# A change to a kernel

A Trainium2 kernel in raw Bass. Each change is traced through the code before it is run; then its result is given, and at the end why.

## The inputs

From the reference program:

~~~python
kernel_name = 'mk_perceiver_d1_seqx_r8_58e566'
~~~

The reference program's inputs, by name, type and shape:

~~~text
x: float32 [32, 64, 256]
ctx_2048: float32 [32, 1601, 256]
L0_xattn_wq: float32 [256, 256]
L0_xattn_bq: float32 [256]
L0_xattn_wkv: float32 [512, 256]
L0_xattn_bkv: float32 [512]
L0_xattn_wp: float32 [256, 256]
L0_xattn_bp: float32 [256]
L0_attn_x_proj_w: float32 [160, 256]
L0_attn_dt_proj_w: float32 [256, 128]
L0_attn_dt_proj_b: float32 [256]
L0_attn_A_log: float32 [256, 16]
L0_attn_D_param: float32 [256]
L0_ffn_gate_w: float32 [64, 256]
L0_ffn_w_gate: float32 [64, 96, 256]
L0_ffn_w_up: float32 [64, 96, 256]
L0_ffn_w_down: float32 [64, 256, 96]
~~~

## The kernel

This version passes the check below. Parts that the changes do not touch are left out, as marked.

~~~python
from contextlib import ExitStack
import numpy as np
import concourse.bass as bass
from concourse import mybir
F32 = mybir.dt.float32
F32R = mybir.dt.float32r
BF16 = mybir.dt.bfloat16
U32 = mybir.dt.uint32
ALU = mybir.AluOpType
ACT = mybir.ActivationFunctionType
AX = mybir.AxisListType
P = 128
B, N, D = 32, 64, 256
M = 1601
H, DH = 16, 16
DT = D // P
TOK = B * N
PAIRS = TOK // P
HG = 8
STRIPS = 4
KT = (M + P - 1) // P
NS, R = 16, 128
E, TOPK, FF = 64, 8, 96
CAP = 2 * TOK * TOPK // E
CT = CAP // P
MAGIC = 12582912.0
EPS = 1e-5
STEPS = 4
SLOTS = STEPS * STRIPS
GROUPS = [range(4 * a, min(4 * a + 4, KT)) for a in range((KT + 3) // 4)]
V_UNITS = [[t for t in (2 * u, 2 * u + 1) if t < KT] for u in range((KT + 1) // 2)]
BANKS = 3
QUADS = 4
CK = (M + QUADS - 1) // QUADS
MC = QUADS * CK
LOWEST = -3.0e38
MIX = {(1, 0): ["O3"], (2, 0): ["oqT"], (2, 1): ["proj"], (3, 0): ["ln2T"], (3, 1): ["xp"], (4, 0): ["dt"],
       (5, 0): ["O0"], (9, 0): ["O1"], (10, 0): ["XQ"], (11, 0): ["Q0"], (11, 1): ["Q1"], (13, 0): ["O2", "yT"],
# ... lines 39 to 46 left out
RING = [job for slot in range(SLOTS) for job in slot_jobs(slot)]
# ... lines 48 to 62 left out
def round_of(i):
    if isinstance(i, int):
        return "start" if i < 0 else "first" if i == 0 else "final" if i == PAIRS - 1 else "drain" if i == PAIRS else "middle"
# ... lines 66 to 101 left out
def after(eng, sem, value):
    if isinstance(value, int) and value <= 0:
        return
    eng.wait_ge(sem, value)
class Chain:
    def __init__(self, eng, sem, turn, per, pause=None):
        self.eng, self.sem, self.base, self.per, self.n, self.pause = eng, sem, turn * per, per, 0, pause
    def __call__(self, ins):
        self.n += 1
        ins.then_inc(self.sem, 1)
        self.eng.wait_ge(self.sem, self.base + self.n)
    def carried(self, ins=None):
        if ins is not None:
            self(ins)
        self.n += 1
        self.eng.memset(self.pause, 0.0).then_inc(self.sem, 1)
    def end(self):
        assert self.n == self.per, self.n
def over_pairs(eng, body):
    body(0, True, False, True)
    body(1, True, True, True)
    with eng.Fori(2, PAIRS - 1) as i:
        body(i, True, True, True)
    body(PAIRS - 1, True, True, False)
    body(PAIRS, False, True, False)
def early(i):
    return isinstance(i, int) and i < 2
def mixer_phase(nc, io, dram):
    with ExitStack() as ctx:
        def sb(name, shape, dt=F32):
            return ctx.enter_context(nc.sbuf_tensor("sb_" + name, shape, dt))
        def sem(name):
            return ctx.enter_context(nc.semaphore(name))
        wq4 = sb("wq4", [P, DT, DT * STRIPS, QUADS, 32])
        wpT = sb("wpT", [P, DT, D])
        wkv_in = sb("wkv_in", [P, DT, 2 * D])
        ctx_t = [sb(f"ctx{n}", [P, DT, MC]) for n in range(2)]
        xpT = sb("xpT", [P, DT, R + 2 * NS])
        dpT = sb("dpT", [P, D])
        gateT = sb("gateT", [P, DT, E])
        cols = sb("cols", [P, 2, DT])
        pair_cols = sb("pair_cols", [P, 2, DT * STRIPS])
        bv_row = sb("bv_row", [P, D])
        bp_row = sb("bp_row", [P, D])
        A = sb("A", [P, DT, NS])
        ident = sb("ident", [P, P])
        quarters = sb("quarters", [P, P // 4])
        by_head = sb("by_head", [P, HG])
        headmask = sb("headmask", [P, 2])
# ... lines 151 to 158 stand in the diff
        V = [sb(f"V{n}", [P, KT, D]) for n in range(2)]
        q_f = sb("q_f", [P, DT * STRIPS, P])
        Q_own = sb("Q_own", [P, STRIPS, 2, N])
# ... lines 162 to 168 left out
        x_q = sb("x_q", [P, D])
# ... lines 170 to 172 left out
        o_tok = sb("o_tok", [P, D])
        oq = o_tok
        x_res = sb("x_res", [P, D])
        x2 = sb("x2", [P, D])
        ln2 = sb("ln2", [P, D])
# ... lines 178 to 186 left out
        u = sb("u", [P, DT, P])
        abar = [sb("abar", [P, NS // 2, P])[:], soft_[:].rearrange("p a h t -> p (a h) t")]
        bx = sb("bx", [P, NS, P])
# ... lines 190 to 196 stand in the diff
        sel = sb("sel", [P, E], BF16)
        slotv = sb("slotv", [P, E])
        base_e = sb("base_e", [P, E])
        top = sb("top", [P, TOPK])
        topi = sb("topi", [P, TOPK], U32)
        topf = sb("topf", [P, 6, TOPK])
        junk = bx[:, 0:4, :].rearrange("p a (b e) -> p (a b) e", e=E)
        sc_idx = sb("sc_idx", [P, TOPK], U32)
        slots_all, scores_all = dram["slots_sb"], dram["scores_sb"]
# ... lines 206 to 209 left out
        consts = sem("consts")
        wq_set = sem("w_set")
# ... lines 212 to 218 stand in the diff
        ring_full = sem("ring_full")
        ring_free = {"act": sem("ring_free_act"), "dve": sem("ring_free_dve")}
# ... lines 221 to 234 left out
        pool_up = sem("pool_up")
        bc_out = sem("bc_out")
# ... lines 237 to 243 stand in the diff
            (wq_rows, io["wq"].rearrange("(k p) i -> p k i", p=P)),
            (wp_rows, io["wp"].rearrange("(k p) i -> p k i", p=P)),
# ... lines 246 to 258 left out
        def strip_of(i, slot):
            return i * SLOTS + slot
        def step_of(i, slot):
            return i * STEPS + slot // STRIPS
        def key_unit(i, slot):
            return slot + STRIPS if slot < 0 else i * SLOTS + slot + STRIPS
        def key_job(i, slot):
            if slot >= STRIPS:
                return i, ("K", slot - STRIPS)
            return i - 1, ("K", slot - STRIPS if round_of(i - 1) == "start" else slot + SLOTS - STRIPS)
        def next_step(slot):
            return divmod((slot // STRIPS + 1) % STEPS, 2)
        def keys_of(i, slot):
            return 1 if slot < 0 else i + 2 if slot >= SLOTS - STRIPS else i + 1
        @block.sync
        def _(sp):
            def x_rows(i):
                return io["x"][bass.ds(i * P, P), :]
            def load_ctx(i, b):
                sp.dma_start(ctx_t[b][:], io["ctxT"][bass.ds(2 * i + b, 1)].rearrange("o (k p) m -> p (o k) m", p=P)).then_inc(ctx_in[b], 16)
            for dst, src in loads:
                sp.dma_start(dst, src).then_inc(w_in, 16)
            sp.dma_start(x_q[:], x_rows(0)).then_inc(x_in, 16)
            for b in range(2):
                load_ctx(0, b)
            def body(i, cur, prev, nxt):
                for slot in range(SLOTS):
                    if slot == 0 and cur and nxt:
                        sp.wait_ge(ring_full, full_at(i - 1, "XQ"))
                        sp.dma_start(x_q[:], x_rows(i + 1)).then_inc(x_in, 16)
                    if slot == 0 and prev:
                        after(sp, dve_up, dve_at(i - 2, "X2"))
                        sp.dma_start(x_res[:], x_rows(i - 1)).then_inc(xr_in, 16)
                    if cur and nxt and slot in (3, 11):
                        sp.wait_ge(ring_full, full_at(i, "K", slot))
                        load_ctx(i + 1, slot // 8)
                    if slot == 3 and prev:
                        sp.wait_ge(ring_free["dve"], free_at(i, "xp"))
                        sp.dma_start(dram["bc"], BCT[:]).then_inc(bc_out, 16)
                        sp.wait_ge(bc_out, i * 16)
                        sp.dma_start(BC[:].rearrange("p n t -> p (n t)"), dram["bc"].rearrange("n t -> (n t)").partition_broadcast(P)).then_inc(bc_in, 16)
# ... lines 300 to 308 stand in the diff
            pool.memset(quarters[:], 0.0).then_inc(consts, 1)
# ... lines 310 to 346 stand in the diff
            def spread_q(i, j):
                b, g = divmod(j, 2)
                turn = i * STEPS + j
                pool.wait_ge(ring_free["dve"], free_at(i - 1, f"Q{g}"))
                after(pool, q_up, turn)
                of_heads = (q_f[:, g * STRIPS:(g + 1) * STRIPS, b * N:(b + 1) * N].unsqueeze(2).to_broadcast([P, STRIPS, 2, N]),
                            headmask[:].unsqueeze(1).unsqueeze(3).to_broadcast([P, STRIPS, 2, N]))
                pool.tensor_tensor(Q_own[:], *of_heads, ALU.mult).then_inc(q_own, 1)
                after(pool, s_done, STRIPS * (turn - 1))
# ... lines 356 to 359 left out
            def scan_input(p, h):
                for half in range(2):
# ... lines 362 to 367 left out
                        pool.wait_ge(dve_up, dve_at(p, "Y0"))
                    pool.tensor_tensor(bx[:, half * (NS // 2):(half + 1) * (NS // 2), :],
# ... lines 370 to 384 stand in the diff
                if cur:
                    spread_q(i, 1)
                if not early(i):
                    scatter(i - 2)
                if prev:
                    pool.wait_ge(dve_up, dve_at(i - 1, "V2"))
                    pool.tensor_tensor(st[:, 9:10], st[:, 8:9], neg_half[:], ALU.pow).then_inc(pool_up, 1)
                if cur and nxt:
                    rstd_q(i + 1)
                if cur:
                    spread_q(i, 2)
                if prev:
                    scan_input(i - 1, 0)
                if cur:
                    spread_q(i, 3)
                if prev:
                    scan_input(i - 1, 1)
                if cur and nxt:
                    spread_q(i + 1, 0)
                if prev:
                    pool.wait_ge(dve_up, dve_at(i - 1, "V3"))
                    pool.tensor_tensor(st[:, 17:18], st[:, 16:17], neg_half[:], ALU.pow).then_inc(pool_up, 1)
            over_pairs(pool, body)
            scatter(PAIRS - 1)
            pool.wait_ge(scattered, 16 * TOPK * PAIRS)
        @block.tensor
        def _(pe):
            def take(i, *job):
                had = held_by(i, *job)
# ... lines 414 to 420 stand in the diff
                    for o in range(DT):
                        ins = pe.transpose(ring[0][:, (k * DT + o) * P:(k * DT + o + 1) * P],
                                           rows[:, o, k * P:(k + 1) * P], ident[:])
# ... lines 424 to 426 left out
            def turn_x(i, pair):
                W = take(i, "XQ")
                pe.wait_ge(lnq_up, pair + 1)
                for k in range(DT):
                    ins = pe.transpose(W[:, k * P:(k + 1) * P], lnq[:, k * P:(k + 1) * P], ident[:])
# ... lines 432 to 459 left out
            def scores(i, slot):
# ... lines 461 to 467 left out
                for n, (q, k) in enumerate(products):
                    for c in range(QUADS):
                        rows = slice(32 * c, 32 * c + 32)
# ... lines 471 to 496 left out
            def turn_o(i, j):
                W = take(i, f"O{j}")
                pe.wait_ge(ot_up, i * SLOTS + (j + 1) % STEPS * STRIPS)
# ... lines 500 to 508 left out
            def rest(i, name):
# ... lines 510 to 545 left out
                if name == "pos":
# ... lines 547 to 549 left out
                    pe.matmul(W[:, E:2 * E], ones[:], sel[:], start=True, stop=True).then_inc(ring_full, 1)
# ... lines 551 to 572 left out
            def body(i, cur, prev, nxt):
                for slot in range(SLOTS):
                    strip = cur if slot else prev
                    v = values_in(slot)
                    if cur:
                        scores(i, slot)
                    if strip:
                        turn(i, slot, 0)
                        turn(i, slot, 1)
                    small(i, slot, 0, cur, prev, nxt)
                    if v and cur and (v[0] or nxt):
                        v_mm(i, *v)
                    if strip:
                        times_v(i, slot, 0)
                        times_v(i, slot, 1)
                    small(i, slot, 1, cur, prev, nxt)
                    if strip:
                        turn(i, slot, 2)
                        turn(i, slot, 3)
                    if cur and (slot < 12 or nxt):
                        k_mm(i, slot)
                    small(i, slot, 2, cur, prev, nxt)
                    if strip:
                        times_v(i, slot, 2)
                        times_v(i, slot, 3)
            over_pairs(pe, body)
        @block.scalar
        def _(act):
# ... lines 601 to 620 left out
            def soft(i, slot, prev):
                act.wait_ge(max_done, strip_of(i, slot) + 1)
                if slot == 0 and prev:
                    act.wait_ge(ring_full, full_at(i - 1, "T", SLOTS - 1, 3))
# ... lines 625 to 644 left out
            def body(i, cur, prev, nxt):
                p = i - 1
                for slot in range(SLOTS):
                    strip = cur if slot else prev
                    if cur if slot > 1 else prev:
                        ot_up_(i, slot, prev)
                    if strip:
                        turned(i, slot, 0)
                        turned(i, slot, 1)
                    if cur:
                        soft(i, slot, prev)
                    if slot == 4 and prev:
                        act.wait_ge(dve_up, dve_at(p, "Z"))
                        act.activation(ez, negz, ACT.Exp).then_inc(act_up, 1)
                    if strip:
                        turned(i, slot, 2)
                    if slot == 4 and prev:
                        act.wait_ge(dve_up, dve_at(p, "EZ"))
                        act.activation(lz, ez1, ACT.Ln).then_inc(act_up, 1)
                    if strip:
                        turned(i, slot, 3)
                    if prev:
                        for part in DECAYS.get(slot, []):
                            decay(p, *part)
                    if cur and (slot < 12 or nxt):
                        k_up(i, slot)
                    if slot == 14 and prev:
                        act.wait_ge(dve_up, dve_at(p, "LOGITS"))
                        act.wait_ge(ring_free["dve"], free_at(i, "logits"))
                        act.activation(pr[:], pr2[:], ACT.Exp, bias=st[:, 24:25], accum_out=st[:, 25:26])\
                           .then_inc(act_up, 1)
            over_pairs(act, body)
        @block.vector
        def _(dve):
# ... lines 679 to 716 left out
            def norm_q(pair):
                link = Chain(dve, dve_q, pair, 9, pause_q[:])
                dve.wait_ge(x_in, 16 * (pair + 1))
# ... lines 720 to 723 left out
            def x_up(i):
                dve.wait_ge(ring_full, full_at(i, "XQ"))
                dve.tensor_copy(xqT[:].rearrange("p k t -> p (k t)"), bank(i, "XQ")[:, 0:D]).then_inc(ring_free["dve"], 1)
            def q_out(i, pair, g):
# ... lines 728 to 730 left out
                dve.scalar_tensor_tensor(
                    q_f[:, own, :], bank(i, f"Q{g}")[:].rearrange("p (s t) -> p s t", s=STRIPS), DH ** -0.5,
                    pair_cols[:, BQ, own].unsqueeze(2).to_broadcast([P, STRIPS, P]), ALU.mult, ALU.add).then_inc(ring_free["dve"], 1)
            def k_low(i, slot):
# ... lines 735 to 737 left out
                dve.scalar_tensor_tensor(K_lo[:, s, 0:CK], bank(i, "K", slot)[:, 0:CK],
                                         pair_cols[:, BK, g * STRIPS + s:g * STRIPS + s + 1],
                                         K_hi[:, s, 0:CK].bitcast(F32), ALU.add, ALU.subtract).then_inc(ring_free["dve"], 1)
            def v_up(i, b, unit):
# ... lines 742 to 745 left out
                dve.tensor_copy(V[b][0:keys_in(tiles[-1]), tiles[0]:tiles[-1] + 1, :].rearrange("p t d -> p (t d)"),
                                bank(i, "V", b, unit)[0:keys_in(tiles[-1]), 0:len(tiles) * D]).then_inc(ring_free["dve"], 1)
# ... lines 748 to 750 left out
            def norm_o(i, j):
# ... lines 752 to 759 left out
                for h in range(2):
                    rows = slice(h * N, (h + 1) * N)
# ... lines 762 to 766 left out
            def copy_out(i, name, dst):
                dve.wait_ge(ring_full, full_at(i, name))
                dve.tensor_copy(dst, bank(i, name)[:, 0:D]).then_inc(ring_free["dve"], 1)
            def states(half):
                return slice(half * (NS // 2), (half + 1) * (NS // 2))
            def scan(p, h, half, link):
# ... lines 773 to 775 left out
                flat = bx[:, states(half), :].rearrange("p n t -> p (n t)")
                dve.tensor_tensor_scan(flat, abar[half].rearrange("p n t -> p (n t)"), flat, 0.0,
                                       ALU.mult, ALU.add).then_inc(dve_up, 1)
            def times_c(p, h, half, link):
                dve.wait_ge(dve_up, dve_at(p, f"S{h}{half}"))
                mine = bx[:, states(half), :]
                link(dve.tensor_tensor(mine, mine, BC[:, NS:2 * NS, :][:, states(half), :], ALU.mult))
            def sum_states(p, h, half, link):
                part = (y, oqT)[half][:, h, :]
                mine = bx[:, states(half), :]
                link(dve.tensor_reduce(part, mine.rearrange("p n t -> p t n"), AX.X, ALU.add))
                if half == 0:
                    dve.scalar_tensor_tensor(part, ln2T[:, h, :], cols[:, DP, h:h + 1], part, ALU.mult, ALU.add)\
                       .then_inc(dve_y, 1)
                else:
                    dve.wait_ge(dve_y, p * DT + h + 1)
                    dve.tensor_tensor(y[:, h, :], y[:, h, :], part, ALU.add).then_inc(dve_up, 1)
            def up(ins):
                ins.then_inc(dve_up, 1)
            def rest_a(i, slot, link):
# ... lines 796 to 798 left out
                if slot == 2:
                    copy_out(i, "oqT", oqT[:].rearrange("p k t -> p (k t)"))
                    dve.wait_ge(xr_in, 16 * i)
                    link(dve.tensor_tensor(x_res[:], x_res[:], bp_row[:], ALU.add))
                if slot == 3:
                    copy_out(i, "ln2T", ln2T[:].rearrange("p k t -> p (k t)"))
                if slot == 4:
                    W = bank(i, "dt")
                    dve.wait_ge(ring_full, full_at(i, "dt"))
                    link(dve.tensor_scalar(z[:, 0, :], W[:, 0:P], cols[:, DTB, 0:1], None, ALU.add))
                    dve.tensor_scalar(z[:, 1, :], W[:, P:2 * P], cols[:, DTB, 1:2], None, ALU.add).then_inc(ring_free["dve"], 1)
# ... lines 810 to 816 stand in the diff
                    up(moments(link, x3[:], 16, 48))
                if slot == 14:
# ... lines 819 to 827 left out
            def rest_b(i, slot, link):
                p = i - 1
                if slot == 1:
                    dve.wait_ge(ring_free["dve"], free_at(i, "O3"))
# ... lines 832 to 838 stand in the diff
                    up(dve.bn_stats(st[:, 40:46], x2[:]))
                    dve.wait_ge(dve_up, dve_at(p, "X2"))
                    link.carried()
                    link(dve.bn_aggr(st[:, 46:48], st[:, 40:46]))
                    up(dve.tensor_scalar(st[:, 8:9], st[:, 47:48], EPS, None, ALU.add))
                    dve.wait_ge(pool_up, pool_at(p, "R2"))
                    up(dve.tensor_scalar(ln2[:], x2[:], st[:, 46:47], st[:, 9:10], ALU.subtract, ALU.mult))
                if slot == 3:
                    after(dve, bc_out, 16 * p)
# ... lines 848 to 851 left out
                if slot == 4:
                    dve.wait_ge(act_up, act_at(p, "EXPZ"))
                    up(dve.tensor_scalar(ez1, ez, 1.0, None, ALU.add))
# ... lines 855 to 858 left out
                    link(dve.scalar_tensor_tensor(dt_[:], z[:], 0.0, negz, ALU.max, ALU.add))
# ... lines 860 to 876 left out
                if slot == 12:
                    times_c(p, 1, 1, link)
# ... lines 879 to 884 stand in the diff
                    up(dve.tensor_reduce(st[:, 24:25], bank(i, "logits")[:, 0:E], AX.X, ALU.max, negate=True))
                    dve.tensor_copy(pr2[:], bank(i, "logits")[:, 0:E]).then_inc(ring_free["dve"], 1)
            def rest_c(i, slot, link):
                if slot == 15:
                    W = bank(i, "pos")
                    dve.wait_ge(ring_full, full_at(i, "pos"))
                    link(dve.tensor_tensor(slotv[:], W[:, 0:E], base_e[:], ALU.add))
                    dve.tensor_tensor(base_e[:], W[:, E:2 * E], base_e[:], ALU.add).then_inc(ring_free["dve"], 1)
            def route(p):
                link = Chain(dve, dve_r, p, ROUTE_LINKS)
                idx, slot_, pos, ok, low, out_ = (topf[:, n, :] for n in range(6))
                link(dve.tensor_copy(idx, topi[:]))
                for t in range(TOPK):
                    ins = dve.scalar_tensor_tensor(junk[:, t, :], iota_e[:], idx[:, t:t + 1], slotv[:], ALU.is_equal,
                                                   ALU.mult, accum_out=slot_[:, t:t + 1])
                link(ins)
                link(dve.scalar_tensor_tensor(pos, idx, -float(CAP), slot_, ALU.mult, ALU.add))
                link(dve.tensor_scalar(ok, pos, float(CAP), None, ALU.is_lt))
                link(dve.tensor_tensor(scores_all[:, bass.ds(p * TOPK, TOPK)], top[:], ok, ALU.mult))
                link(dve.tensor_scalar(low, pos, float(CAP - 1), None, ALU.min))
                link(dve.scalar_tensor_tensor(low, idx, float(CAP), low, ALU.mult, ALU.add))
                link(dve.tensor_copy(slots_all[:, bass.ds(p * TOPK, TOPK)], low))
                link(dve.tensor_scalar(out_, ok, -float(2 * E * CAP), float(2 * E * CAP), ALU.mult, ALU.add))
                dve.tensor_tensor(out_, out_, slot_, ALU.add).then_inc(dve_r, 1)
                dve.wait_ge(dve_r, p * ROUTE_LINKS + ROUTE_LINKS)
                after(dve, scattered, 16 * TOPK * p)
                up(dve.tensor_copy(sc_idx[:], out_))
# ... lines 912 to 919 left out
            def body(i, cur, prev, nxt):
                link = Chain(dve, dve_b, i - 1, B_LINKS, pause[:])
                for slot in range(SLOTS):
                    v = values_in(slot)
                    if cur:
                        strip_max(i, slot)
                    if slot == 0 and not early(i):
                        route(i - 2)
                    if cur and slot in (5, 9, 13):
                        norm_o(i, slot // STRIPS - 1)
                    if slot == 10 and cur and nxt:
                        x_up(i)
                    if slot == 11 and cur and nxt:
                        q_out(i, i + 1, 0)
                    if prev:
                        rest_a(i, slot, link)
                    if v and cur and (v[0] or nxt):
                        v_up(i, *v)
                    if slot == 11 and cur and nxt:
                        q_out(i, i + 1, 1)
                    if prev:
                        rest_b(i, slot, link)
                    if cur and (slot < 12 or nxt):
                        k_low(i, slot)
                    if prev:
                        rest_c(i, slot, link)
                    if slot == 3 and cur and nxt:
                        norm_q(i + 1)
                if prev:
                    link.end()
            over_pairs(dve, body)
            route(PAIRS - 1)
def expert_phase(nc, io, dram):
    with ExitStack() as ctx:
        def sb(name, shape, dt=F32):
            return ctx.enter_context(nc.sbuf_tensor("sb_" + name, shape, dt))
# ... lines 956 to 966 stand in the diff
        x_hi, x_lo = ([sb(f"x_{m}{n}", [P, DT, CAP], F32R) for n in range(2)] for m in ("hi", "lo"))
        sg = sb("sg", [FF, CAP])
        hid = [sb(f"hid{n}", [FF, CAP]) for n in range(2)]
        ys = [sb(f"ys{n}", [P, CT, D]) for n in range(2)]
        XT = [ctx.enter_context(nc.psum_tensor(f"XT{k}", [P, CAP], F32)) for k in range(DT)]
        G = ctx.enter_context(nc.psum_tensor("G", [P, CAP], F32))
# ... lines 973 to 986 stand in the diff
        x_lo_up = sem("x_lo_up")
        g_done = sem("g_done")
# ... lines 989 to 993 left out
        y_out = [sem(f"y_out{n}") for n in range(2)]
        block = ctx.enter_context(nc.Block())
        def over_experts(eng, body):
            for e in range(2):
                body(e, e)
            with eng.Fori(1, E // 2 - 1) as two:
                for n in range(2):
                    body(2 * two + n, n)
            for e in range(E - 2, E):
                body(e, e % 2)
        def first(e):
            return isinstance(e, int) and e == 0
        def last(e):
            return isinstance(e, int) and e == E - 1
        def early(e):
            return isinstance(e, int) and e < 2
        def in_count(e, n, each=16):
# ... lines 1011 to 1031 stand in the diff
                store(e, e % 2)
            for n in range(2):
                sp.wait_ge(y_out[n], 16 * (E // 2))
        @block.gpsimd
        def _(pool):
            pool.memset(ident[:], 0.0).then_inc(e_const, 1)
            pool.wait_ge(e_const, 1)
# ... lines 1039 to 1065 stand in the diff
                pe.wait_ge(x_lo_up, DT * (e + 1))
                after(pe, hid_up, e)
                for m, (dst, done) in enumerate(((G, g_done), (U, gu_done))):
# ... lines 1069 to 1073 left out
            def down(e, n):
                pe.wait_ge(hid_up, e + 1)
                pe.wait_ge(wd_in[n], in_count(e, n))
                for m in range(2):
                    after(pe, y_up[m], e)
                for c in range(CT):
# ... lines 1080 to 1090 stand in the diff
                if not last(e):
                    turn(e + 1, 1 - n)
                if not first(e):
                    down(e - 1, 1 - n)
            over_experts(pe, body)
            down(E - 1, (E - 1) % 2)
        @block.scalar
        def _(act):
            def split(e, n):
                act.wait_ge(wgu_in[n], in_count(e, n))
                after(act, gu_done, e - 1)
                act.activation(w_hi[n][:], wgu[n][:], ACT.Copy).then_inc(w_hi_up, 1)
                for k in range(DT):
                    act.wait_ge(xt_done, DT * e + k + 1)
                    act.activation(x_hi[n][:, k, :], XT[k][:], ACT.Copy).then_inc(x_hi_up, 1)
            def out(e, n):
                act.wait_ge(y_done, e + 1)
                if not early(e):
                    act.wait_ge(y_out[n], (e - n) * 8)
                act.activation(ys[n][:, 0:2, :], Y[0][:], ACT.Copy).then_inc(y_up[0], 1)
            def body(e, n):
                act.wait_ge(g_done, e + 1)
                after(act, hid_up, e)
                act.activation(sg[:], G[0:FF, :], ACT.Silu).then_inc(sg_up, 1)
                if not last(e):
                    split(e + 1, 1 - n)
                if not first(e):
                    out(e - 1, 1 - n)
            split(0, 0)
            over_experts(act, body)
# ... lines 1121 to 1129 stand in the diff
                for k in range(DT):
                    dve.wait_ge(x_hi_up, DT * e + k + 1)
                    dve.tensor_tensor(x_lo[n][:, k, :], XT[k][:], x_hi[n][:, k, :].bitcast(F32), ALU.subtract)\
                       .then_inc(x_lo_up, 1)
            def out(e, n):
                dve.wait_ge(y_done, e + 1)
                if not early(e):
                    dve.wait_ge(y_out[n], (e - n) * 8)
                dve.tensor_copy(ys[n][:, 2:4, :], Y[1][:]).then_inc(y_up[1], 1)
            def body(e, n):
                dve.wait_ge(gu_done, e + 1)
                dve.wait_ge(sg_up, e + 1)
                after(dve, y_done, e - 1)
                dve.tensor_tensor(hid[n][:], U[0:FF, :], sg[:], ALU.mult).then_inc(hid_up, 1)
                if not last(e):
                    split(e + 1, 1 - n)
                if not first(e):
                    out(e - 1, 1 - n)
            split(0, 0)
            over_experts(dve, body)
            out(E - 1, (E - 1) % 2)
def combine_phase(nc, io, dram, out):
    with ExitStack() as ctx:
        def sb(name, shape, dt=F32):
            return ctx.enter_context(nc.sbuf_tensor("sb_" + name, shape, dt))
        def sem(name):
            return ctx.enter_context(nc.semaphore(name))
        pause = sb("pause3", [P, 1])
        zeros = sb("zeros", [P, 1])
        acc = [sb(f"acc{n}", [P, D]) for n in range(2)]
        yg = [[sb(f"yg{n}_{t}", [P, D]) for t in range(TOPK)] for n in range(2)]
        idx = [sb(f"cidx{n}", [P, TOPK], U32) for n in range(2)]
        sc = [sb(f"csc{n}", [P, TOPK]) for n in range(2)]
        x_in = [sem(f"cx_in{n}") for n in range(2)]
        idx_up = sem("cidx_up")
# ... lines 1165 to 1177 left out
        def _(sp):
            def load(i, n):
                if not (isinstance(i, int) and i < 2):
                    sp.wait_ge(o_out[n], (i - n) * 8)
                sp.dma_start(acc[n][:], dram["x3"][bass.ds(i * P, P), :]).then_inc(x_in[n], 16)
            def body(i, n):
                load(i, n)
                sp.wait_ge(acc_up, TOPK * (i + 1))
                sp.dma_start(out[bass.ds(i * P, P), :], acc[n][:]).then_inc(o_out[n], 16)
            over_tiles(sp, body)
            for n in range(2):
                sp.wait_ge(o_out[n], 16 * (PAIRS // 2))
        @block.gpsimd
        def _(pool):
            pool.memset(zeros[:], 0.0).then_inc(zero_up, 1)
            pool.wait_ge(zero_up, 1)
            def body(i, n):
                if not (isinstance(i, int) and i < 2):
                    pool.wait_ge(y_in[n], (i - n) * (8 * TOPK))
                    pool.wait_ge(acc_up, TOPK * (i - 1))
                after(pool, idx_up, 2 * i)
                pool.tensor_copy(idx[n][:], dram["slots_sb"][:, bass.ds(i * TOPK, TOPK)]).then_inc(idx_up, 1)
                pool.wait_ge(idx_up, 2 * i + 1)
                pool.tensor_tensor(pause[:], zeros[:], zeros[:], ALU.add).then_inc(idx_up, 1)
                for t in range(TOPK):
                    pool.indirect_dma_start(yg[n][t][:], None, dram["y"],
                                            bass.IndirectOffsetOnAxis(ap=idx[n][:, t:t + 1], axis=0)).then_inc(y_in[n], 16)
            over_tiles(pool, body)
        @block.vector
        def _(dve):
            def body(i, n):
                dve.tensor_copy(sc[n][:], dram["scores_sb"][:, bass.ds(i * TOPK, TOPK)]).then_inc(sc_up, 1)
                dve.wait_ge(sc_up, i + 1)
                dve.wait_ge(x_in[n], (i - n) * 8 + 16)
                dve.wait_ge(y_in[n], (i - n) * (8 * TOPK) + 16 * TOPK)
                for t in range(TOPK):
                    dve.scalar_tensor_tensor(acc[n][:], yg[n][t][:], sc[n][:, t:t + 1], acc[n][:], ALU.mult, ALU.add)\
                       .then_inc(acc_up, 1)
                    dve.wait_ge(acc_up, i * TOPK + t + 1)
            over_tiles(dve, body)
def perceiver(nc, ins, out):
    with ExitStack() as ctx:
# ... lines 1220 to 1227 stand in the diff
        }
        mixer_phase(nc, ins, dram)
        expert_phase(nc, ins, dram)
        combine_phase(nc, ins, dram, out)
def laid_out(inputs):
# ... lines 1233 to 1237 left out
    ctxT = np.zeros((B, D, QUADS, CK), dtype=a["ctx_2048"].dtype)
    ctxT[:, :, 0, :] = a["ctx_2048"].transpose(0, 2, 1)[:, :, :CK]
    ctxT[:, :, 1:, :CK - 1] = a["ctx_2048"].transpose(0, 2, 1)[:, :, CK:].reshape(B, D, QUADS - 1, CK - 1)
    x = a["x"]
    return {
        "x": x.reshape(TOK, D),
        "ctxT": ctxT.reshape(B, D, MC),
        "wq": a["L0_xattn_wq"], "bq": pair_cols(a["L0_xattn_bq"]),
        "wkvT": a["L0_xattn_wkv"].T,
        "bk": pair_cols(a["L0_xattn_bkv"][:D]), "bv": a["L0_xattn_bkv"][D:],
# ... lines 1248 to 1251 left out
        "wgu": np.concatenate([a["L0_ffn_w_gate"].transpose(0, 2, 1), a["L0_ffn_w_up"].transpose(0, 2, 1)], axis=2),
        "wdT": a["L0_ffn_w_down"].transpose(0, 2, 1),
    }
def kernel(**inputs):
# ... lines 1256 to 1258 left out
    arrays, ins = {}, {}
    for name, a in laid_out(inputs).items():
        a = np.ascontiguousarray(a)
        arrays[name] = a
        ins[name] = nc.dram_tensor(name, a.shape, mybir.dt.from_np(a.dtype), kind="ExternalInput").ap()
# ... lines 1264 to 1267 left out
~~~

## The check

Each version is built for the chip and then run in the instruction-level simulator with its race detector on. The run must end, and the outputs must be finite and agree with the reference within bounds. A version can fail by a data race, a semaphore race, a deadlock, NaN or inf, wrong values, a read of memory that it has not written, or a refusal by the build. The simulator fills memory that was never written with NaN and refuses most reads of bytes that still belong to an earlier tile.

## Change 1, to the kernel above

~~~diff
--- before.py
+++ after.py
@@ -151,8 +151,6 @@
         before = sb("before", [P, P], BF16)
         ones = sb("ones", [P, P], BF16)
         iota_e = sb("iota_e", [P, E])
-        tokid = sb("tokid", [P, 1])
-        tile_rows = sb("tile_rows", [P, 1])
         pause, pause_q, pause_p = (sb(n, [P, 1]) for n in ("pause", "pause_q", "pause_p"))
         neg_half = sb("neg_half", [P, 1])
         K_hi, K_lo = (sb(f"K_{m}", [P, STRIPS, CK + 1], F32R) for m in ("hi", "lo"))
@@ -190,7 +188,7 @@
         wq_rows, wp_rows = (bx[:, n:n + 4, :].rearrange("p (k a) b -> p k (a b)", k=DT) for n in (4, 8))
         y = z
         x3 = x2
-        ln3 = ln2
+        ln3 = sb("ln3", [P, D])
         ln3T = oqT
         pr = sb("pr", [P, E])
         pr2 = sb("pr2", [P, E])
@@ -212,7 +210,6 @@
         a_set = sem("a_set")
         lowest = sem("lowest")
         w_mm = sem("w_mm")
-        table_zero = sem("table_zero")
         ctx_in = [sem(f"ctx_in{n}") for n in range(2)]
         x_in = sem("x_in")
         xr_in = sem("xr_in")
@@ -237,7 +234,7 @@
         bc_in = sem("bc_in")
         x3_out = sem("x3_out")
         scattered = sem("scattered")
-        tokid_up = sem("tokid_up")
+        idx_seen = sem("idx_seen")
         dve_w, dve_q, dve_o, dve_b, dve_y, dve_r = (sem(f"dve_{n}") for n in ("w", "q", "o", "b", "y", "r"))
         block = ctx.enter_context(nc.Block())
         loads = (
@@ -300,9 +297,8 @@
                     if slot == 13 and prev:
                         sp.wait_ge(dve_up, dve_at(i - 1, "LN3"))
                         sp.dma_start(dram["x3"][bass.ds((i - 1) * P, P), :], x3[:]).then_inc(x3_out, 16)
-                        sp.dma_start(dram["ln3"][bass.ds((i - 1) * P, P), :], ln3[:]).then_inc(x3_out, 16)
             over_pairs(sp, body)
-            sp.wait_ge(x3_out, 32 * PAIRS)
+            sp.wait_ge(x3_out, 16 * PAIRS)
         @block.gpsimd
         def _(pool):
             pool.memset(ident[:], 0.0).then_inc(consts, 1)
@@ -310,37 +306,30 @@
             pool.memset(by_head[:], 1.0).then_inc(consts, 1)
             pool.memset(ones[:], 1.0).then_inc(consts, 1)
             pool.memset(neg_half[:], -0.5).then_inc(consts, 1)
-            pool.memset(bx[:, 0:2, :], 0.0).then_inc(consts, 1)
             for part in (K_hi, K_lo):
                 pool.memset(part[:, :, CK:CK + 1].bitcast(F32), 0.0).then_inc(consts, 1)
             pool.iota(iota_e[:], [[1, E]], base=0, channel_multiplier=0,
                       allow_small_or_imprecise_dtypes=True).then_inc(consts, 1)
-            pool.iota(tokid[:], [[0, 1]], base=-P, channel_multiplier=1,
-                      allow_small_or_imprecise_dtypes=True).then_inc(consts, 1)
             pool.iota(base_e[:], [[CAP, E]], base=0, channel_multiplier=0,
                       allow_small_or_imprecise_dtypes=True).then_inc(consts, 1)
-            pool.memset(tile_rows[:], float(P)).then_inc(consts, 1)
-            pool.wait_ge(consts, 12)
+            pool.wait_ge(consts, 9)
             pool.affine_select(out=ident[:], in_=ident[:], compare_op=ALU.not_equal, fill=1.0, base=0,
                                pattern=[[-1, P]], channel_multiplier=1).then_inc(consts, 1)
             pool.affine_select(out=by_head[:], in_=by_head[:], compare_op=ALU.is_ge, fill=0.0, base=0,
                                pattern=[[-DH, HG]], channel_multiplier=1).then_inc(consts, 1)
             pool.affine_select(out=before[:], in_=ones[:], compare_op=ALU.is_gt, fill=0.0, base=0,
                                pattern=[[1, P]], channel_multiplier=-1).then_inc(consts, 1)
-            pool.dma_start(dram["table"].rearrange("(p c) o -> p (c o)", p=P),
-                           bx[:, 0:2, :].rearrange("p a b -> p (a b)")).then_inc(table_zero, 16)
-            pool.wait_ge(consts, 15)
+            pool.wait_ge(consts, 12)
             pool.affine_select(out=by_head[:], in_=by_head[:], compare_op=ALU.is_ge, fill=0.0, base=DH - 1,
                                pattern=[[DH, HG]], channel_multiplier=-1).then_inc(consts, 1)
             pool.tensor_tensor(quarters[:], ident[:, 0:32], ident[:, 32:64], ALU.add).then_inc(consts, 1)
-            pool.wait_ge(consts, 17)
+            pool.wait_ge(consts, 14)
             pool.tensor_tensor(by_head[:, 0:4], by_head[:, 0:4], by_head[:, 4:8], ALU.add).then_inc(consts, 1)
             pool.tensor_tensor(quarters[:], quarters[:], ident[:, 64:96], ALU.add).then_inc(consts, 1)
-            pool.wait_ge(consts, 19)
+            pool.wait_ge(consts, 16)
             pool.tensor_tensor(headmask[:], by_head[:, 0:2], by_head[:, 2:4], ALU.add).then_inc(consts, 1)
             pool.tensor_tensor(quarters[:], quarters[:], ident[:, 96:128], ALU.add).then_inc(consts, 1)
-            pool.wait_ge(consts, 21)
-            pool.wait_ge(table_zero, 16)
+            pool.wait_ge(consts, 18)
             def rstd_q(i):
                 pool.wait_ge(var_up, i + 1)
                 pool.tensor_tensor(st[:, 1:2], st[:, 0:1], neg_half[:], ALU.pow).then_inc(rstd_up, 1)
@@ -370,15 +359,13 @@
                                        u[:, h, :].unsqueeze(1).to_broadcast([P, NS // 2, P]),
                                        BC[:, half * (NS // 2):(half + 1) * (NS // 2), :], ALU.mult).then_inc(pool_up, 1)
             def scatter(p):
-                after(pool, scattered, 16 * TOPK * p)
-                pool.tensor_tensor(tokid[:], tokid[:], tile_rows[:], ALU.add).then_inc(tokid_up, 1)
-                pool.wait_ge(tokid_up, 2 * p + 1)
                 pool.wait_ge(dve_up, dve_at(p, "ROUTE"))
-                pool.tensor_tensor(pause_p[:], tile_rows[:], tile_rows[:], ALU.add).then_inc(tokid_up, 1)
+                pool.tensor_tensor(pause_p[:], neg_half[:], neg_half[:], ALU.add).then_inc(idx_seen, 1)
+                pool.wait_ge(idx_seen, p + 1)
                 for t in range(TOPK):
                     pool.indirect_dma_start(
-                        dram["table"], bass.IndirectOffsetOnAxis(ap=sc_idx[:, t:t + 1], axis=0),
-                        tokid[:], None, bounds_check=E * CAP - 1, oob_is_err=False).then_inc(scattered, 16)
+                        dram["xe"], bass.IndirectOffsetOnAxis(ap=sc_idx[:, t:t + 1], axis=0),
+                        ln3[:], None, bounds_check=E * CAP - 1, oob_is_err=False).then_inc(scattered, 16)
             rstd_q(0)
             spread_q(0, 0)
             def body(i, cur, prev, nxt):
@@ -414,7 +401,7 @@
                 if had is not None:
                     pe.wait_ge(ring_free[freed_by(had[1])], free_at(had[0], *had[1]))
                 return ring[bank_of(i, *job)]
-            pe.wait_ge(consts, 21)
+            pe.wait_ge(consts, 18)
             for n, rows in enumerate((wq_rows, wp_rows)):
                 pe.wait_ge(wq_set, 2 * n + 1)
                 for k in range(DT):
@@ -810,7 +797,7 @@
                     dve.wait_ge(ring_free["dve"], free_at(i, "dt"))
                     up(dve.scalar_tensor_tensor(negz, z[:], -1.0, z[:], ALU.mult, ALU.min))
                 if slot == 13:
-                    after(dve, x3_out, 32 * p)
+                    after(dve, x3_out, 16 * p)
                     dve.wait_ge(ring_full, full_at(i, "yT"))
                     dve.tensor_tensor(x3[:], bank(i, "yT")[:, 0:D], x2[:], ALU.add).then_inc(ring_free["dve"], 1)
                     dve.wait_ge(ring_free["dve"], free_at(i, "yT"))
@@ -832,7 +819,7 @@
                     link(dve.tensor_tensor(oq[:], o_tok[:], bv_row[:], ALU.add))
                     up(quantise(link, oq[:], oq[:], 4))
                 if slot == 2:
-                    after(dve, x3_out, 32 * p)
+                    after(dve, x3_out, 16 * p)
                     dve.wait_ge(ring_full, full_at(i, "proj"))
                     dve.tensor_tensor(x2[:], bank(i, "proj")[:, 0:D], x_res[:], ALU.add).then_inc(ring_free["dve"], 1)
                     dve.wait_ge(ring_free["dve"], free_at(i, "proj"))
@@ -879,6 +866,7 @@
                     sum_states(p, 1, 1, link)
                 if slot == 13:
                     dve.wait_ge(pool_up, pool_at(p, "R3"))
+                    after(dve, scattered, 16 * TOPK * p)
                     up(dve.tensor_scalar(ln3[:], x3[:], st[:, 54:55], st[:, 17:18], ALU.subtract, ALU.mult))
                 if slot == 14:
                     dve.wait_ge(ring_full, full_at(i, "logits"))
@@ -956,11 +944,7 @@
         def sem(name):
             return ctx.enter_context(nc.semaphore(name))
         ident = sb("ident2", [P, P])
-        pause = sb("pause2", [P, 1])
-        table = sb("table_sb", [E, CAP])
-        idx_all = sb("idx_all", [P, E * CT], U32)
-        idx = [sb(f"idx{n}", [P, CT], U32) for n in range(2)]
-        xg = [[sb(f"xg{n}_{c}", [P, D]) for c in range(CT)] for n in range(2)]
+        xg = [sb(f"xg{n}", [P, CT, D]) for n in range(2)]
         wgu = [sb(f"wgu{n}", [P, DT, 2 * FF]) for n in range(2)]
         wd = [sb(f"wd{n}", [FF, D]) for n in range(2)]
         w_hi, w_lo = ([sb(f"w_{m}{n}", [P, DT, 2 * FF], F32R) for n in range(2)] for m in ("hi", "lo"))
@@ -973,14 +957,10 @@
         U = ctx.enter_context(nc.psum_tensor("U", [P, CAP], F32))
         Y = [ctx.enter_context(nc.psum_tensor(f"Y{k}", [P, 2, D], F32)) for k in range(2)]
         e_const = sem("e_const")
-        tab_in = sem("tab_in")
-        tab_t = sem("tab_t")
-        tab_up = sem("tab_up")
         wgu_in = [sem(f"wgu_in{n}") for n in range(2)]
         wd_in = [sem(f"wd_in{n}") for n in range(2)]
         w_hi_up = sem("w_hi_up")
         w_lo_up = sem("w_lo_up")
-        idx_up = sem("idx_up")
         x_in = [sem(f"ex_in{n}") for n in range(2)]
         xt_done = sem("xt_done")
         x_hi_up = sem("x_hi_up")
@@ -1011,21 +991,25 @@
             return (e - n) * (each // 2) + each
         @block.sync
         def _(sp):
-            sp.dma_start(table[:], dram["table"].rearrange("(e c) o -> e (c o)", e=E)).then_inc(tab_in, 16)
+            def load_x(e, n):
+                after(sp, xt_done, DT * (e - 1))
+                sp.dma_start(xg[n][:], dram["xe"][bass.ds(e * CAP, CAP), :].rearrange("(p c) d -> p c d", p=P)).then_inc(x_in[n], 16)
             def load_gu(e, n):
                 after(sp, w_lo_up, e - 1)
                 sp.dma_start(wgu[n][:], io["wgu"][bass.ds(e, 1)].rearrange("o (k p) f -> p (o k) f", p=P)).then_inc(wgu_in[n], 16)
             def store(e, n):
                 for m in range(2):
                     sp.wait_ge(y_up[m], e + 1)
-                sp.dma_start(dram["y"][bass.ds(e * CAP, CAP), :].rearrange("(c p) d -> p c d", p=P), ys[n][:]).then_inc(y_out[n], 16)
+                sp.dma_start(dram["y"][bass.ds(e * CAP, CAP), :].rearrange("(p c) d -> p c d", p=P), ys[n][:]).then_inc(y_out[n], 16)
             def body(e, n):
                 if not last(e):
+                    load_x(e + 1, 1 - n)
                     load_gu(e + 1, 1 - n)
                 after(sp, y_done, e - 1)
                 sp.dma_start(wd[n][:], io["wdT"][bass.ds(e, 1)].rearrange("o f d -> (o f) d")).then_inc(wd_in[n], 16)
                 if not early(e):
                     store(e - 2, n)
+            load_x(0, 0)
             load_gu(0, 0)
             over_experts(sp, body)
             for e in range(E - 2, E):
@@ -1039,27 +1023,14 @@
             pool.affine_select(out=ident[:], in_=ident[:], compare_op=ALU.not_equal, fill=1.0, base=0,
                                pattern=[[-1, P]], channel_multiplier=1).then_inc(e_const, 1)
             pool.wait_ge(e_const, 2)
-            pool.wait_ge(tab_up, 1)
-            def body(e, n):
-                if not early(e):
-                    pool.wait_ge(x_in[n], in_count(e, n, 16 * CT) - 16 * CT)
-                    pool.wait_ge(xt_done, DT * (e - 1))
-                after(pool, idx_up, 2 * e)
-                pool.tensor_copy(idx[n][:], idx_all[:, bass.ds(e * CT, CT)]).then_inc(idx_up, 1)
-                pool.wait_ge(idx_up, 2 * e + 1)
-                pool.tensor_tensor(pause[:], ident[:, 0:1], ident[:, 0:1], ALU.add).then_inc(idx_up, 1)
-                for c in range(CT):
-                    pool.indirect_dma_start(xg[n][c][:], None, dram["ln3"],
-                                            bass.IndirectOffsetOnAxis(ap=idx[n][:, c:c + 1], axis=0)).then_inc(x_in[n], 16)
-            over_experts(pool, body)
         @block.tensor
         def _(pe):
             def turn(e, n):
-                pe.wait_ge(x_in[n], in_count(e, n, 16 * CT))
+                pe.wait_ge(x_in[n], in_count(e, n))
                 after(pe, x_lo_up, DT * e)
                 for k in range(DT):
                     for c in range(CT):
-                        ins = pe.transpose(XT[k][:, c * P:(c + 1) * P], xg[n][c][:, k * P:(k + 1) * P], ident[:])
+                        ins = pe.transpose(XT[k][:, c * P:(c + 1) * P], xg[n][:, c, k * P:(k + 1) * P], ident[:])
                     ins.then_inc(xt_done, 1)
             def gate_up(e, n):
                 pe.wait_ge(w_lo_up, e + 1)
@@ -1080,11 +1051,6 @@
                     ins = pe.matmul(Y[c // 2][:, c % 2, :], hid[n][:, c * P:(c + 1) * P], wd[n][:], start=True, stop=True)
                 ins.then_inc(y_done, 1)
             pe.wait_ge(e_const, 2)
-            pe.wait_ge(tab_in, 16)
-            for c in range(CT):
-                ins = pe.transpose(Y[0][:, 0, c * E:(c + 1) * E], table[:, c * P:(c + 1) * P], ident[0:E, 0:E])
-            ins.then_inc(tab_t, 1)
-            pe.wait_ge(tab_up, 1)
             turn(0, 0)
             def body(e, n):
                 gate_up(e, n)
@@ -1121,9 +1087,6 @@
             out(E - 1, (E - 1) % 2)
         @block.vector
         def _(dve):
-            dve.wait_ge(tab_t, 1)
-            dve.tensor_copy(idx_all[:].rearrange("p (e c) -> p c e", c=CT),
-                            Y[0][:, 0, 0:CT * E].rearrange("p (c e) -> p c e", c=CT)).then_inc(tab_up, 1)
             def split(e, n):
                 dve.wait_ge(w_hi_up, e + 1)
                 dve.tensor_tensor(w_lo[n][:], wgu[n][:], w_hi[n][:].bitcast(F32), ALU.subtract).then_inc(w_lo_up, 1)
@@ -1220,8 +1183,7 @@
         dram = {
             "bc": nc.dram_tensor("bc_scratch", (2 * NS, P), F32).ap(),
             "x3": nc.dram_tensor("x3_scratch", (TOK, D), F32).ap(),
-            "ln3": nc.dram_tensor("ln3_scratch", (TOK, D), F32).ap(),
-            "table": nc.dram_tensor("table_scratch", (E * CAP, 1), F32).ap(),
+            "xe": nc.dram_tensor("xe_scratch", (E * CAP, D), F32).ap(),
             "y": nc.dram_tensor("y_scratch", (E * CAP, D), F32).ap(),
             "slots_sb": ctx.enter_context(nc.sbuf_tensor("slots_all", [P, PAIRS * TOPK], U32)),
             "scores_sb": ctx.enter_context(nc.sbuf_tensor("scores_all", [P, PAIRS * TOPK], F32)),
~~~

### Trace

1. Hunks in order.
- 151: drops `tokid`, `tile_rows`.
- 190: `ln3` gets its own [P, D] buffer, 1024 bytes per partition.
- 212, 237: drop `table_zero`; `tokid_up` becomes `idx_seen`.
- 300: SP stores only x3, so `x3_out` rises by 16 a pair.
- 310: drops the bx memset, two constants and the DMA that zeroed the table; the counts on `consts` shrink.
- 370: the scatter sends rows of `ln3` to `dram["xe"]`.
- 414: PE waits for `consts` 18.
- 810, 832: DVE waits for `16 * p`.
- 879: a wait on `scattered` before `ln3` is written.
- 956, 973: table and index tiles go; `xg` is [P, CT, D].
- 1011: SP loads `xg` and stores y as `(p c)`.
- 1039, 1080, 1121: the gathers and the table turn go.
- 1220: DRAM `xe` replaces `ln3` and `table`.

2. Do the `consts` counts fit? Memsets of ident, quarters, by_head, ones and neg_half are 5, K_hi and K_lo make 7, two iotas make 9. Three affine_selects give 12, then pairs give 14, 16 and 18. PE waits for 18. Waits on `consts` in left-out lines cannot be read. The printed counts agree. The memset covered bx[:, 0:2], while `wq_rows` and `wp_rows` sit at bx[:, 4:12], so no printed reader loses its bytes.

3. Can `ln3` be overwritten while a scatter reads it? LN3 of pair p is written in DVE body p+1, slot 13. `scatter(p)` runs in Pool body p+2, behind `pool.wait_ge(dve_up, dve_at(p, "ROUTE"))`, and `route(p)` is at slot 0 of DVE body p+2, after LN3. The next write is LN3 of p+1, slot 13 of body p+2, behind `after(dve, scattered, 16 * TOPK * p)`, where that p is one larger. For pair 1 it wants 128, exactly the eight scatters of pair 0. For pair 15 it wants 1920, scatters 0 to 14. Scatter 15 comes only after `route(PAIRS - 1)`, so no later increment can fill the count. The buffer is safe.

4. Does that wait close a cycle? Pool body i issues `scatter(i - 2)` after `spread_q(i, 1)`, and needs ROUTE from slot 0 of DVE body i. DVE waits at slot 13, and the R3 of the same pair is issued after the scatter on Pool. Q_own for step 1 depends on work of earlier slots. No cycle appears in the printed waits.

5. `x3_out`: one DMA a pair, so the waits for 16p at X2 and X3 cover stores 0 to p-1, and the end wait is 256. The removed store was the reader that needed `ln3` stable for SP; the remaining async reader is the scatter of step 3. PE's transpose of `ln3` feeds logits of the same pair, consumed at slot 14, long before the next LN3. The separate buffer also leaves `ln2` untouched at slot 13. This holds.

6. `sc_idx`: `after(dve, scattered, 16 * TOPK * p)` in `route` still guards its rewrite. `idx_seen` rises once per scatter and is waited for at p+1. `neg_half` is written before the `consts` wait for 9. Valid destinations are unique slots; a dropped pair gets `2 * E * CAP` added and fails `bounds_check=E * CAP - 1`. All clear.

7. Expert loads. `load_x(e, n)` waits for `xt_done` 2(e-1), i.e. turns up to e-2, the last reader of `xg[n]`. For e=2: 2, turn 0. For e=63: 124, turns 0 to 61. `in_count` gives 16 for e=0 and 1, 32 for e=2 and 3, 512 for e=62 and 63, one DMA per semaphore in flight. PE turns e+1 in body e, while SP issues that load in body e ahead of `load_gu`. No cycle there. Pool finishes `scattered` at 2048 before the mixer block closes, so the rows of `xe` are landed.

8. Row order: partition p, column c holds slot 4p+c (CT = 4). PE turns c into columns c*128+p, `down` puts it back to partition p of Y[c // 2][:, c % 2], and the store uses `(p c)`. Loads and stores use the same permutation, and combine finds its slots.

9. Who writes every byte of `xe` that `load_x` reads? CAP = 2*2048*8/64 = 512, so `xe` has 64*512 = 32768 rows. Its only writer is the scatter: 16 pairs * 8 * 128 = 16384 rows at most, fewer with drops. `load_x` reads `bass.ds(e * CAP, CAP)` for all 64 experts, so all 32768. At least 16384 rows are read without having been written. Before the change the table was zeroed, and an empty slot gathered token 0 of a fully written ln3. Nothing plays that part now.

10. What do those rows hold? NaN from the simulator's fill. They go into `xg`, then `pe.transpose`, then the ACT Copy into x_hi, the DVE subtract into x_lo, the matmuls, Silu, hid, ys and dram y. Could NaN stay harmless? Slots are moving columns in gate_up and output rows in down, so an empty slot stays in its own row there. Combine reads only filled rows: a dropped choice is clamped to CAP-1 of a full expert. If the transpose only moves data, the final output could stay finite. The Trainium skill gives it as `in.T @ identity`; if zero times NaN is summed, one empty slot in a 128-slot block spoils the filled ones too. Either way NaN occupies operands of many engine instructions on the way.

11. Space: `ln3` adds 1 KiB, and the total cannot be formed from the printed lines. The new operands are legal: an SBUF source for an indirect scatter issued by Pool, contiguous 4 KiB runs per partition for `xg`, a contiguous slice into PE.

12. Weighing. Ordering and counts hold throughout. One fault is certain on every schedule: at least half of `xe` is read unwritten and carries NaN through the expert phase. The same event could be named a read of unwritten memory, but the fill lets the DMA read it as data, so NaN is the form likely to be met first. A pass remains possible only if NaN in unused rows is tolerated and the transpose does not mix them. The forecast is NaN on the way.

Verdict before the run: it produces NaN or inf (chance of passing: 14 in 100).

### Result

The version produced NaN or inf.

~~~text
NonfiniteError: xe_scratch has 63488 nan elements, 48.4375%
~~~

## Trying a fix

Steps 9 and 10 found this fault. The message's 63488 NaN elements are 248 rows of D = 256, and 48.4375% makes them part of 131072 elements, the CAP = 512 rows that one `load_x` reads from `xe_scratch`. Those slots were never scattered to.

~~~diff
--- before.py
+++ after.py
@@ -236,4 +236,6 @@
         scattered = sem("scattered")
         idx_seen = sem("idx_seen")
+        xe_set = sem("xe_set")
+        xe_zero = sem("xe_zero")
         dve_w, dve_q, dve_o, dve_b, dve_y, dve_r = (sem(f"dve_{n}") for n in ("w", "q", "o", "b", "y", "r"))
         block = ctx.enter_context(nc.Block())
@@ -279,4 +281,7 @@
             for b in range(2):
                 load_ctx(0, b)
+            sp.wait_ge(xe_set, 1)
+            sp.dma_start(dram["xe"].rearrange("(c p) d -> p c d", p=P),
+                         ln3[:].unsqueeze(1).to_broadcast([P, E * CAP // P, D])).then_inc(xe_zero, 16)
             def body(i, cur, prev, nxt):
                 for slot in range(SLOTS):
@@ -307,4 +312,5 @@
             pool.memset(ones[:], 1.0).then_inc(consts, 1)
             pool.memset(neg_half[:], -0.5).then_inc(consts, 1)
+            pool.memset(ln3[:], 0.0).then_inc(xe_set, 1)
             for part in (K_hi, K_lo):
                 pool.memset(part[:, :, CK:CK + 1].bitcast(F32), 0.0).then_inc(consts, 1)
@@ -868,4 +874,5 @@
                     dve.wait_ge(pool_up, pool_at(p, "R3"))
                     after(dve, scattered, 16 * TOPK * p)
+                    dve.wait_ge(xe_zero, 16)
                     up(dve.tensor_scalar(ln3[:], x3[:], st[:, 54:55], st[:, 17:18], ALU.subtract, ALU.mult))
                 if slot == 14:
~~~

The broadcast of the zeroed `ln3` writes all 32768 rows. DVE waits for `xe_zero` before the first LN3, and `scatter(0)` waits for the later ROUTE, so both overwrites follow the zeroing. The counts on `consts` and the space total stay. SP issues the DMA before any cyclic work, with about 2048 descriptors per engine. The risks are the build's handling of the zero-step source and a hidden later fault; a pass is likely. Chance of passing: 85 in 100.

The patched version passed the check.

The run confirms that zeroing `xe` before the scatters satisfies the check; the patched version was not run on a chip. The patch cures the fault and keeps the direct scatter. It costs one DMA that writes all of `xe`, and the first LN3 cannot start until that DMA ends. A zeroed tile of its own would let the wait move from DVE to `scatter(0)` on Pool, at 1 KiB more per partition; the printed lines do not show whether the extra tile fits.

## Why change 1 failed

The rule comes from the check's text: memory never written is NaN, and a version can fail by NaN or inf. In the kernel before the change, the zeroed `table` made an empty slot gather row 0 of a fully written `ln3`. The change removed the table, its zeroing and the gather together.

On a chip (not run) finite leftovers would stay in unused rows. A leftover NaN could spread if the transpose, given by the Trainium skill's page "TensorE: Matmul & The Clock Gate" as `in.T @ identity`, sums it; that is unclear.

The trace in hindsight. The forecast was right. Step 9 decided it, and it holds.

Step 10's "NaN occupies operands of many engine instructions on the way" and step 12's "the fill lets the DMA read it as data" are guesses that no run shows: the message names `xe_scratch` itself, so the check likely objected at the load. Whether the transpose mixes NaN into filled rows stays open.

The counts recompute: `consts` 9, 12, 14, 16, 18; `x3_out` 256; `scattered` 128, 1920, 2048; `in_count` 16, 32, 512. Step 2 could not see left-out waits on `consts`, and step 11 could not form the space total. The patched version adds no buffer and passes, so `ln3` fits and those waits are met.

To carry over. When a gather through an index table is replaced by a scatter into a packed buffer that is then read whole, count the rows written against the rows read, and find what used to give the empty slots a value.
